# A change to a kernel

A Trainium2 kernel in raw Bass. Each change is traced through the code before it is run; then its result is given, and at the end why.

## The inputs

From the reference program:

~~~python
kernel_name = 'mk_decoder_postln_d2_seqx_r4_229e72'
~~~

The reference program's inputs, by name, type and shape:

~~~text
x: float32 [4, 512, 256]
ctx_1024: float32 [4, 1601, 256]
fside_1xSxS2_0: float32 [1, 512, 1601]
mask_BxS2_if1: int32 [4, 1601]
L0_attn_theta_K: float32 [256, 256]
L0_attn_theta_V: float32 [256, 256]
L0_attn_theta_Q: float32 [256, 256]
L0_attn_W0: float32 [256, 256]
L0_attn_b0: float32 [256]
L0_xattn_W1: float32 [256, 256]
L0_xattn_b1: float32 [256]
L0_xattn_W2: float32 [256, 256]
L0_xattn_b2: float32 [256]
L0_ffn_Wr: float32 [256, 8]
L0_ffn_br: float32 [8]
L0_ffn_Wi: float32 [8, 256, 1024]
L0_ffn_bi: float32 [8, 1024]
L0_ffn_Wg: float32 [8, 256, 1024]
L0_ffn_bg: float32 [8, 1024]
L0_ffn_Wo: float32 [8, 1024, 256]
L0_ffn_bo: float32 [8, 256]
L0_ffn_gamma: float32 [8, 256]
L0_ffn_beta: float32 [8, 256]
L1_attn_w_qkv: float32 [768, 256]
L1_attn_w_out: float32 [256, 256]
L1_xattn_Wq: float32 [256, 256]
L1_xattn_bq: float32 [256]
L1_xattn_Wk: float32 [256, 256]
L1_xattn_bk: float32 [256]
L1_xattn_Wv: float32 [256, 256]
L1_xattn_bv: float32 [256]
L1_xattn_Wo: float32 [256, 256]
L1_xattn_bo: float32 [256]
L1_ffn_ln_gamma: float32 [256]
L1_ffn_ln_beta: float32 [256]
L1_ffn_fc1_q: int32 [256, 1024]
L1_ffn_fc1_scales: float32 [2, 1024]
L1_ffn_fc1_bias: float32 [1024]
L1_ffn_fc2_q: int32 [1024, 256]
L1_ffn_fc2_scales: float32 [8, 256]
L1_ffn_fc2_bias: float32 [256]
~~~

## The kernel

This version passes the check below. Parts that the changes do not touch are left out, as marked.

~~~python
import math
from contextlib import ExitStack
import numpy as np
import concourse.bass as bass
from concourse import mybir
P = 128
B, S, D = 4, 512, 256
T = B * S
NT = T // P
KD = D // P
TPB = S // P
S2 = 1601
NK2 = (S2 + P - 1) // P
F = 1024
NF = F // P
E = 8
# ... lines 17 to 19 left out
F16 = mybir.dt.float16
BF16 = mybir.dt.bfloat16
I32 = mybir.dt.int32
# ... lines 23 to 26 left out
class Norm:
    def __init__(self, ctx, nc, name, X, eps, side=None):
        self.nc, self.X, self.eps = nc, X, eps
        sb = lambda n, s: ctx.enter_context(nc.sbuf_tensor(f"{name}_{n}", s, F32, side=side))
        sem = lambda n: ctx.enter_context(nc.semaphore(f"{name}_{n}"))
# ... lines 32 to 45 left out
    def statistics(self, dve, c, sum_ready, first=0, per=1):
        for t in range(c * TPB, (c + 1) * TPB):
            dve.wait_ge(sum_ready, first + t // per + 1)
# ... lines 49 to 57 left out
    def inverse_deviation(self, pool, c, tiles=None):
        first, end = tiles or (c * TPB, (c + 1) * TPB)
        g = slice(first, end)
        pool.wait_ge(self.mv_ready, end)
# ... lines 62 to 81 left out
    def finish(self, dve, sum_ready, first=0, out=None):
# ... lines 83 to 89 left out
        nc.tensor.matmul(bank, ident, x, start=True, stop=True)
# ... lines 91 to 98 left out
def copy_turned(nc, act, dst, banks, c, turned, copied):
    for h in range(KD):
        act.wait_ge(turned, KD * c + h + 1)
        nc.scalar.activation(dst[:, h, c * S:(c + 1) * S], banks[h][:], ACT.Copy).then_inc(copied, 1)
# ... lines 103 to 105 left out
def phase_ttt(nc, ctx, dram, X, XT, ident, early):
    sb = lambda n, s, dt=F32: ctx.enter_context(nc.sbuf_tensor(f"A_{n}", s, dt))
    sem = lambda n: ctx.enter_context(nc.semaphore(f"A_{n}"))
# ... lines 109 to 126 left out
    loaded, small_loaded, x_loaded = sem("loaded"), sem("small_loaded"), sem("x_loaded")
# ... lines 128 to 163 left out
    with nc.Block() as block:
        @block.sync
        def _(sp):
# ... lines 167 to 176 left out
            sp.dma_start(ident[:], dram["identity"]).then_inc(loaded, 16)
# ... lines 178 to 185 left out
        def _(pe):
            mm = nc.tensor.matmul
# ... lines 188 to 287 left out
            def solve(n):
# ... lines 289 to 294 left out
                mm(banks[2 + n % 2][:, 0:D], YI[:, b, i * P:(i + 1) * P], R[:, n % 2, :], start=True, stop=True).then_inc(u_ready, 1)
# ... lines 296 to 300 left out
            pe.wait_ge(loaded, 16)
# ... lines 302 to 316 left out
        def _(act):
# ... lines 318 to 334 left out
            def place_blocks(b):
                act.wait_ge(cleared, 1)
                act.wait_ge(inv_ready, small_steps - B + b + 1)
                for h, r in enumerate(halves):
                    nc.scalar.activation(full(b, h, h), view(XY[:, b, 1, :])[r], ACT.Copy).then_inc(blocks_placed, 1)
            for n, (m, b) in enumerate(steps):
# ... lines 341 to 344 left out
                nc.scalar.activation(P1[r, n % 4, :], banks[n % 2][r, 0:TPB * HB], ACT.Copy).then_inc(cx_copied, 1)
# ... lines 346 to 350 left out
            for n, (b, i) in enumerate(blocks):
                act.wait_ge(u_ready, n + 1)
                nc.scalar.activation(U[:, b * TPB + i, :], banks[2 + n % 2][:, 0:D], ACT.Copy).then_inc(u_copied, 1)
# ... lines 354 to 469 left out
HALVES = SLOTS // P
TILES = (2 * T + E * (SLOTS - 1)) // SLOTS
COLS = TILES * HALVES
PAIRS = 2 * NT
# ... lines 474 to 476 left out
PIECE = WCOL // PIECES
W_SLOTS = 3
# ... lines 479 to 486 stand in the diff
TABLE_W = max(w.stop for w in TABLE.values())
SPLIT_FROM = 8
# ... lines 489 to 491 left out
RING_SLOTS = 6
PART_SLOTS = 4
# ... lines 494 to 498 left out
class Early:
    def __init__(self, ctx, nc, dram):
        self.nc, self.dram = nc, dram
        sb = lambda n, s, dt=F32: ctx.enter_context(nc.sbuf_tensor(f"early_{n}", s, dt))
        sem = lambda n: ctx.enter_context(nc.semaphore(f"early_{n}"))
        self.G, self.g = sb("G", [P, KD, D]), sb("g", [P, KD])
        self.ctxT, self.bias, self.more = sb("ctxT", [P, 2, S2]), sb("bias", [P, S2]), sb("more", [P, 2, S2])
        self.more_loaded = [sem(f"more_loaded{i}") for i in range(2)]
        self.T_parts, self.q_parts = sb("T_parts", [P, 2, KD, S2], F16), sb("q_parts", [P, 2, KD, S], F16)
        self.T_high, self.T_low, self.asked, self.q_high, self.q_low = (sem(n) for n in ("T_high", "T_low", "asked", "q_high", "q_low"))
        self.w_loaded, self.ctx_loaded, self.bias_loaded = sem("w_loaded"), sem("ctx_loaded"), sem("bias_loaded")
        self.product, self.copied, self.bias_scaled = sem("product"), sem("copied"), sem("bias_scaled")
        self.loaded, self.scaled, self.high, self.low, self.stored = (sem(f"split_{n}") for n in ("loaded", "scaled", "high", "low", "stored"))
    def places(self, W1, W2T, small, W12, free):
# ... lines 513 to 515 left out
        self.parts = free[:, 1, 0:PIECE].bitcast(F16).rearrange("p (a w) -> p a w", a=2)
    def sync(self, sp):
        dram = self.dram
# ... lines 519 to 524 left out
        sp.dma_start(self.bias[:], dram["fside"][0:P]).then_inc(self.bias_loaded, 16)
    def sync_pieces(self, sp, steps_done, steps):
        for n in range(SPLIT_FROM):
            if n:
                sp.wait_ge(self.low, n)
            e, q = divmod(n, PIECES)
            sp.dma_start(self.w, self.dram["w_experts"][e, :, q * PIECE:(q + 1) * PIECE]).then_inc(self.loaded, 16)
# ... lines 532 to 542 left out
    def store(self, sp, n):
        e, q = divmod(n, PIECES)
# ... lines 545 to 556 left out
    def scalar(self, act, banks, kind):
        a = self.nc.scalar.activation
        q = Q_SCALE * float(D) ** -0.5
        for h in range(2):
            act.wait_ge(self.product, 2 * kind + h + 1)
            if kind == 0:
                o = a(self.W12[:, h, :], banks[h][:, 0:D], ACT.Copy)
# ... lines 564 to 570 left out
    def context_high(self, act, k):
        act.wait_ge(self.ctx_loaded, 16 * KD)
        self.nc.scalar.activation(self.T_parts[:, 0, k, :], self.ctxT[:, k, :], ACT.Copy, scale=C_SCALE).then_inc(self.T_high, 1)
# ... lines 574 to 583 left out
    def queries_high(self, act, banks):
        for m in range(KD):
            act.wait_ge(self.asked, m + 1)
            self.nc.scalar.activation(self.q_parts[:, 0, m, :], banks[m][:], ACT.Identity, bias=self.g[:, m:m + 1]).then_inc(self.q_high, 1)
# ... lines 588 to 592 left out
    def scale_bias(self, pool):
        pool.wait_ge(self.bias_loaded, 16)
        self.nc.gpsimd.tensor_scalar(self.bias[:], self.bias[:], S_SCALE, 0.0, ALU.mult, ALU.add).then_inc(self.bias_scaled, 1)
    def piece(self, pool, n, step):
        g = self.nc.gpsimd
        if step == 0:
            pool.wait_ge(self.loaded, 16 * (n + 1))
# ... lines 600 to 608 left out
class Route:
    def __init__(self, ctx, nc, dram, XT):
        self.nc, self.dram, self.XT = nc, dram, XT
        sb = lambda n, s, dt=F32: ctx.enter_context(nc.sbuf_tensor(f"route_{n}", s, dt, side="right"))
        sem = lambda n: ctx.enter_context(nc.semaphore(f"route_{n}"))
# ... lines 614 to 616 left out
        self.loaded, self.x_stored = sem("loaded"), sem("x_stored")
        self.routed, self.logits_ready, self.top_ready = sem("routed"), sem("logits_ready"), sem("top_ready")
        self.index_ready, self.index_known = sem("index_ready"), sem("index_known")
    def sync(self, sp):
        sp.dma_start(self.Wr[:], self.dram["L0_ffn_Wr"]).then_inc(self.loaded, 16)
        sp.dma_start(self.br[:], self.dram["L0_ffn_br"]).then_inc(self.loaded, 16)
        sp.dma_start(self.lanes[:], self.dram["moe_lanes"]).then_inc(self.loaded, 16)
    def tensor(self, pe, c, out, tiles=range(TPB)):
        if c == 0:
            pe.wait_ge(self.loaded, 48)
# ... lines 627 to 631 left out
    def vector(self, dve, c, out, nth=None, first=0, end=TPB):
        v, u, nth, tiles = self.nc.vector, c % 2, c if nth is None else nth, range(first, end)
        dve.wait_ge(self.routed, nth + 1)
        v.tensor_tensor(self.logits[:, u, first:end], out[:, first * E:end * E].rearrange("p (t e) -> p t e", e=E),
                        self.br[:].rearrange("p (a e) -> p a e", a=1).broadcast_to([P, end - first, E]), ALU.add).then_inc(self.logits_ready, 1)
        dve.wait_ge(self.logits_ready, nth + 1)
        for t in tiles:
            v.max(self.top8[:, c * TPB + t, :], self.logits[:, u, t, :]).then_inc(self.top_ready, 1)
        dve.wait_ge(self.top_ready, c * TPB + end)
# ... lines 641 to 644 left out
        dve.wait_ge(self.index_ready, c * TPB + end)
        v.tensor_copy(self.index_f[:, c * TPB + first:c * TPB + end, :], self.index8[:, first:end, 0:2]).then_inc(self.index_known, 1)
# ... lines 647 to 649 left out
        self.first = len(self.jobs)
# ... lines 651 to 671 left out
def phase_cross0(nc, ctx, dram, X, XT, ident, early, route):
    sb = lambda n, s, dt=F32: ctx.enter_context(nc.sbuf_tensor(f"B_{n}", s, dt))
    sem = lambda n: ctx.enter_context(nc.semaphore(f"B_{n}"))
# ... lines 675 to 677 left out
    bias = sb("bias", [P, TPB - 1, S2])
# ... lines 679 to 685 left out
    ring = [ctx.enter_context(nc.psum_tensor(f"B_ring{i}", [P, S], F32)) for i in range(3)]
# ... lines 687 to 689 left out
    last_turned, last_copied = sem("last_turned"), sem("last_copied")
    piece_loaded, w_stored, bias_loaded = sems("piece_loaded", RING_SLOTS), sems("w_stored", PART_SLOTS), sems("bias_loaded", TPB)
# ... lines 692 to 711 left out
    use = {u: r for r, u in enumerate(uses)}
# ... lines 713 to 741 left out
    with nc.Block() as block:
        @block.sync
        def _(sp):
            def load(j):
                job = jobs[j]
                to, signal = place(j), piece_loaded[j % RING_SLOTS]
                if job[0] == "W":
                    e, q = divmod(job[1], PIECES)
                    sp.dma_start(to[:, 0:PIECE], dram["w_experts"][e, :, q * PIECE:(q + 1) * PIECE]).then_inc(signal, 16)
                elif job[0] == "T":
                    sp.dma_start(to, dram["ctxT"][job[1], job[2] * P:(job[2] + 1) * P]).then_inc(signal, 16)
                else:
                    k0, k1 = N_PIECES[job[2]]
                    if k1 < NK2:
                        sp.dma_start(to[:, 0:(k1 - k0) * D].rearrange("p (k d) -> p k d", d=D),
                                     dram["ctx"][job[1], k0 * P:k1 * P].rearrange("(k p) d -> p k d", p=P)).then_inc(signal, 16)
                    else:
                        sp.dma_start(to[0:key_rows(k0), 0:D], dram["ctx"][job[1], k0 * P:S2]).then_inc(signal, 16)
# ... lines 760 to 764 left out
            for j in range(4, len(jobs) + RING_SLOTS):
# ... lines 766 to 771 left out
                if j < 4 + TPB - 1:
                    t = j - 3
                    sp.dma_start(bias[:, t - 1, :], dram["fside"][t * P:(t + 1) * P]).then_inc(bias_loaded[t], 16)
# ... lines 775 to 779 left out
        def _(pe):
            mm = nc.tensor.matmul
            def ring_free(r):
                if r >= 3:
                    pe.wait_ge(ring_high, highs(r - 2))
                    pe.wait_ge(ring_low, lows(r - 2))
                    if routes(r - 2):
                        pe.wait_ge(route.logits_ready, routes(r - 2))
# ... lines 788 to 794 left out
            def scores(n, chunks):
                b, t = divmod(n, TPB)
                if chunks[0] == 0:
                    pe.wait_ge(scores_read, n)
                    if t == 0 and b >= 1:
                        wait_split(pe, pieces.index[("T", b, KD - 1)])
                        pe.wait_ge(ring_low, lows(use[("q", b, KD - 1)] + 1))
                for c in chunks:
                    w = min(S, S2 - c * S)
                    q = 0
                    for k in range(KD):
                        for x, y in ((0, 0), (1, 0), (0, 1)):
                            last = mm(scores_ps[:, c * S:c * S + w], q2_parts[b % 2][:, x, k, t * P:(t + 1) * P],
# ... lines 808 to 811 left out
            def turn_probs(n, g):
                r = use[("p", n, g)]
                ring_free(r)
                for q, kt in enumerate(groups[g]):
                    rows = key_rows(kt)
                    last = nc.tensor.transpose(ring[r % 3][0:rows, q * P:(q + 1) * P], probs[:, n % 2, kt * P:kt * P + rows], ident[:])
                last.then_inc(ring_ready, 1)
            def turn_x(c):
                pe.wait_ge(norm.normed, (c + 1) * TPB)
                for h in range(KD):
                    r = use[("x", c, h)]
                    ring_free(r)
                    for t in range(TPB):
                        last = nc.tensor.transpose(ring[r % 3][:, t * P:(t + 1) * P], X[:, c * TPB + t, h * P:(h + 1) * P], ident[:])
                    last.then_inc(ring_ready, 1)
            def attend(n):
                b, t = divmod(n, TPB)
# ... lines 829 to 832 left out
                pe.wait_ge(ring_low, lows(use[("p", n, 3)] + 1))
                if n >= 2:
                    pe.wait_ge(sum_ready, n - 1)
                for kt in range(NK2):
                    rows = key_rows(kt)
                    for i, (x, y) in enumerate(((0, 0), (1, 0), (0, 1))):
                        last = mm(av_ps[:, n % 2, :], PT[0:rows, n % 2, x, kt, :], N_parts[0:rows, b % 2, y, kt, :],
# ... lines 840 to 843 left out
            for n in range(NT):
                b, t = divmod(n, TPB)
# ... lines 846 to 857 left out
                if t == ROUTE_AT and b >= 1:
                    ring_free(use[("r", b - 1, 0)])
                    pe.wait_ge(ring_high, highs(use[("x", b - 1, KD - 1)] + 1))
                    route.tensor(pe, b - 1, route_ps(b - 1))
                attend(n)
            def turn_last(h, tiles):
                r = use[("x", B - 1, h)]
                for t in tiles:
                    last = nc.tensor.transpose(ring[r % 3][:, t * P:(t + 1) * P], X[:, (B - 1) * TPB + t, h * P:(h + 1) * P], ident[:])
                return last
            pe.wait_ge(norm.normed, NT - 1)
            for h in range(KD):
                ring_free(use[("x", B - 1, h)])
                turn_last(h, range(TPB - 1)).then_inc(last_turned, 1)
            spin(nc, scores_ps[:, 0:S], ident[:], XT[:, 0, 0:S], 1)
            ring_free(use[("r", B - 1, 0)])
            pe.wait_ge(last_copied, 2)
            route.tensor(pe, B - 1, route_ps(B - 1), range(TPB - 1))
            pe.wait_ge(norm.normed, NT)
            for h in range(KD):
                turn_last(h, [TPB - 1]).then_inc(last_turned, 1)
            pe.wait_ge(last_copied, 4)
            route.tensor(pe, B - 1, route_ps(B - 1), [TPB - 1])
            spin(nc, scores_ps[:, 0:S], ident[:], XT[:, 0, 0:S], 1)
        def prob_group(n, g, a):
            k0, k1 = groups[g][0], groups[g][-1] + 1
            r = key_rows(k1 - 1) if k1 - k0 == 1 else P
            bank = ring[use[("p", n, g)] % 3]
            return PT[0:r, n % 2, a, k0:k1, :], bank[0:r, 0:(k1 - k0) * P].rearrange("p (k c) -> p k c", c=P)
        @block.scalar
        def _(act):
            a = nc.scalar.activation
            def split_high(j):
                i = pieces.weights_before(j)
                if jobs[j][0] == "W":
# ... lines 893 to 895 left out
                    a(w_parts[:, i % PART_SLOTS, 0, :], place(j)[:, 0:PIECE], ACT.Copy, scale=W_SCALE).then_inc(high, 1)
                else:
                    (to_high, _), part = halves(jobs[j])
                    wait_landed(act, j)
                    a(to_high, part(place(j)), ACT.Copy, scale=C_SCALE).then_inc(high, 1)
            def queries(b):
                for m in range(KD):
                    r = use[("q", b, m)]
# ... lines 904 to 906 left out
                    a(q2_parts[b % 2][:, 0, m, :], ring[r % 3][:], ACT.Identity, bias=early.g[:, m:m + 1]).then_inc(ring_high, 1)
            def exponentials(n):
                act.wait_ge(max_ready, n + 1)
                a(probs[:, n % 2, :], probs[:, n % 2, :], ACT.Exp, bias=neg_top[:, n % 2:n % 2 + 1], scale=1.0 / S_SCALE,
                  accum_out=total[:, n % 2:n % 2 + 1]).then_inc(probs_ready, 1)
            def round_probs(n, g):
                act.wait_ge(ring_ready, highs(use[("p", n, g)] + 1))
# ... lines 914 to 917 left out
            def normalize(c):
                act.wait_ge(shift_ready, 2 * (c + 1))
                for t in range(c * TPB, (c + 1) * TPB):
                    a(X[:, t, :], X[:, t, :], ACT.Identity, bias=shift[:, t:t + 1], scale=norm.rstd[:, t:t + 1]).then_inc(norm.normed, 1)
# ... lines 922 to 931 stand in the diff
                    act.wait_ge(ring_ready, highs(r + 1))
                    a(XT[:, h, c * S:(c + 1) * S], ring[r % 3][:], ACT.Copy).then_inc(ring_high, 1)
# ... lines 934 to 937 left out
            for n in range(NT):
                b, t = divmod(n, TPB)
# ... lines 940 to 946 left out
                    queries(b + 1)
                if t == NORM_AT and b >= 1:
# ... lines 949 to 956 stand in the diff
            g = nc.gpsimd
            def split(job):
# ... lines 959 to 970 left out
            def scale_bias(t):
                pool.wait_ge(bias_loaded[t], 16)
                x = bias[:, t - 1, :]
# ... lines 974 to 991 left out
        def _(dve):
# ... lines 993 to 1002 left out
            def queries(b):
                for m in range(KD):
                    r = use[("q", b, m)]
                    dve.wait_ge(ring_high, highs(r + 1))
                    v.scalar_tensor_tensor(q2_parts[b % 2][:, 1, m, :], ring[r % 3][:], early.g[:, m:m + 1], q2_parts[b % 2][:, 0, m, :],
                                           ALU.add, ALU.subtract).then_inc(ring_low, 1)
            def maximum(n):
                t, i = n % TPB, slice(n % 2, n % 2 + 1)
# ... lines 1011 to 1018 left out
            def inverse(n):
                i = slice(n % 2, n % 2 + 1)
# ... lines 1021 to 1024 left out
            def rest_probs(n, g):
                dve.wait_ge(ring_high, highs(use[("p", n, g)] + 1))
# ... lines 1027 to 1036 left out
            for n in range(NT):
                b, t = divmod(n, TPB)
# ... lines 1039 to 1054 left out
                if t == ROUTE_AT and b >= 1:
                    route.vector(dve, b - 1, route_ps(b - 1))
                if n > NT - TPB:
                    norm.statistics_of(dve, n - 1, sum_ready)
# ... lines 1059 to 1075 stand in the diff
        self.dram = dram
        self.y_rows = nc.dram_tensor("y_rows", (PAIRS * P + COLS * P, D), F32, kind="Internal").ap()
        self.scattered = [ctx.enter_context(nc.semaphore(f"carried_scattered{i}")) for i in range(N_SLOTS)]
        self.w_loaded = ctx.enter_context(nc.semaphore("carried_w_loaded"))
    def place(self, ctx, nc):
        sb = lambda n, s, dt=F32: ctx.enter_context(nc.sbuf_tensor(f"carried_{n}", s, dt, side="right"))
        self.N, self.target_i = sb("N", [P, N_SLOTS, D]), sb("target_i", [P, COLS], I32)
        self.share = sb("share", [P, 2, NT])
        self.w, self.tri = sb("w", [P, KD, 3 * D]), sb("tri", [P, 2, P], F16)
# ... lines 1085 to 1087 left out
    def all_scattered(self, eng):
        for i in range(N_SLOTS):
            eng.wait_ge(self.scattered[i], 16 * len(range(i, COLS, N_SLOTS)))
def phase_moe(nc, ctx, held, dram, X, XT, ident, gathered, carried, route):
    sb = lambda n, s, dt=F32: ctx.enter_context(nc.sbuf_tensor(f"C_{n}", s, dt))
    ps = lambda n, s: ctx.enter_context(nc.psum_tensor(f"C_{n}", s, F32))
    sem = lambda n: held.enter_context(nc.semaphore(f"C_{n}"))
    sems = lambda n, k: [sem(f"{n}{i}") for i in range(k)]
    y_rows, scattered, N, target_i = carried.y_rows, carried.scattered, carried.N, carried.target_i
    table, prefix = sb("table", [P, TABLE_W]), sb("prefix", [P, 2, P], F16)
    lists = sb("lists", [P, (P + COLS) * GROUP + PAIRS], F16)
    rows_list = lists[:, 0:P * GROUP].rearrange("p (c n) -> p c n", n=GROUP)
    cols_list = lists[:, P * GROUP:(P + COLS) * GROUP].rearrange("p (c n) -> p c n", n=GROUP)
    codes_list = lists[:, (P + COLS) * GROUP:].rearrange("p (g n) -> p g n", n=GROUP)
    bias = sb("bias", [P, E, 2 * NF])
    const = lambda n: table[:, TABLE[n]]
    top8, index_f, share = route.top8, route.index_f, carried.share
    chosen, mask = sb("chosen", [P, 2, E, NT]), sb("mask", [P, E, NT], F16)
    upto, before = sb("upto", [P, E * NT]), sb("before", [P, E * NT])
    count, more, need, ends, shift = sb("count", [P, E]), sb("more", [P, E, E]), sb("need", [P, E]), sb("ends", [P, E]), sb("shift", [P, E])
    ones = sb("ones", [P, E * NT])
# ... lines 1109 to 1117 stand in the diff
    past, expert, expert_i = sb("past", [P, TILES, E]), sb("expert", [P, TILES]), sb("expert_i", [P, TILES], I32)
    W = sb("W", [P, W_SLOTS, 2, WCOL], F16)
    tail, b_cols = sb("tail", [P, W_SLOTS, 3, D]), sb("b_cols", [P, W_SLOTS, 2 * NF])
    xs = sb("xs", [P, X_SLOTS, HALVES, D])
    x_high, x_low = sb("x_high", [P, 2, KD, SLOTS], F16), sb("x_low", [P, 2, KD, SLOTS], F16)
    gelu, gate, h = (sb(n, [P, 2, 2, SLOTS]) for n in ("gelu", "gate", "h"))
    h_high, h_low = sb("h_high", [P, 2, NF, SLOTS], F16), sb("h_low", [P, 2, NF, SLOTS], F16)
# ... lines 1125 to 1127 left out
    small_ps = ps("small", [P, S])
    prefix_ps, total_ps = (small_ps[:, i * P:(i + 1) * P] for i in range(1, 3))
    found_ps = small_ps[:, 3 * P:3 * P + 2 * COLS]
# ... lines 1131 to 1137 stand in the diff
    in_col_ready, rows_known, difference_ready = sem("in_col_ready"), sem("rows_known"), sem("difference_ready")
    source_ready, target_ready, expert_ready, share_ready = sem("source_ready"), sem("target_ready"), sem("expert_ready"), sem("share_ready")
    w_loaded, tail_loaded = sems("w_loaded", W_SLOTS), sems("tail_loaded", W_SLOTS)
# ... lines 1141 to 1143 left out
    y2_ready, base_ready, r_ready = sem("y2_ready"), sem("base_ready"), sem("r_ready")
    stats_ready, mv_ready, ve_ready, rstd_ready = sem("stats_ready"), sem("mv_ready"), sem("ve_ready"), sem("rstd_ready")
    n_ready, g_ready, b_ready = sem("n_ready"), sem("g_ready"), sem("b_ready")
# ... lines 1147 to 1154 stand in the diff
                u = s % W_SLOTS
                e = sp.value_load(expert_i[0:1, s:s + 1], min_val=0, max_val=E - 1)
# ... lines 1157 to 1164 left out
                sp.dma_start(b_cols[:, u], bias[:, ds(e, 1), :].rearrange("p e j -> p (e j)")).then_inc(tail_loaded[u], 16)
            carried.load_weights(sp)
        @block.tensor
# ... lines 1168 to 1174 stand in the diff
            mm(prefix_ps, prefix[:, 0, :], flat, start=True, stop=True).then_inc(counted, 1)
            spin(nc, y_ps[0][:].rearrange("p a s -> p (a s)"), ident[:], XT[:, 0, 0:S], 7)
            pe.wait_ge(part_ready, 1)
# ... lines 1178 to 1186 stand in the diff
                if s >= 1:
                    pe.wait_ge(x_low_ready, s)
# ... lines 1189 to 1192 left out
            def first(s, j):
# ... lines 1194 to 1199 left out
                for i in range(2):
                    parts = [(k, a, x) for k in range(KD) for a, x in ((0, x_high), (0, x_low), (1, x_high))]
                    for q, (k, a, x) in enumerate(parts):
                        at_w = (i * KD + k) * F + j * P
                        last = mm(y_ps[n % Y_BANKS][:, i, :], W[:, u, a, at_w:at_w + P], x[:, s % 2, k, :],
                                  start=(q == 0), stop=(q == len(parts) - 1))
                last.then_inc(y_ready, 1)
            def second(s, q):
# ... lines 1208 to 1210 left out
                for j in range(NF):
# ... lines 1212 to 1214 left out
                    for i, (hp, a) in enumerate(((h_high, 0), (h_high, 1), (h_low, 0))):
                        last = mm(y2_ps[q][:], hp[:, s % 2, j, q * P:(q + 1) * P], W[:, u, a, at_w:at_w + D],
# ... lines 1217 to 1220 left out
            for s in range(TILES + 1):
                if s < TILES:
                    first(s, 0)
                    first(s, 1)
                if s >= 1:
                    second(s - 1, 0)
                if s < TILES:
                    first(s, 2)
# ... lines 1229 to 1232 left out
                if s < TILES:
                    for j in range(3, NF):
                        first(s, j)
        @block.scalar
        def _(act):
            act.wait_ge(in_col_ready, 1)
            nc.scalar.activation(found[:, :, 0], in_col[:], ACT.Copy, scale=const("part")).then_inc(part_ready, 1)
            act.wait_ge(difference_ready, 1)
            nc.scalar.activation(share[:, 1, :], share[:, 1, :], ACT.Exp).then_inc(exp_ready, 1)
            def round_x(s):
# ... lines 1243 to 1245 left out
                nc.scalar.activation(x_high[:, s % 2], xT_ps[:], ACT.Copy).then_inc(x_high_ready, 1)
            def gates(s, j):
                n, u = s * NF + j, s % W_SLOTS
                pair, i = divmod(n, 2)
# ... lines 1250 to 1254 left out
                nc.scalar.activation(gelu[:, pair % 2, i, :], y_ps[n % Y_BANKS][:, 0, :], ACT.Gelu, bias=b_cols[:, u, j:j + 1],
                                     scale=1.0 / W_SCALE).then_inc(gelu_ready, 1)
                nc.scalar.activation(gate[:, pair % 2, i, :], y_ps[n % Y_BANKS][:, 1, :], ACT.Tanh, bias=b_cols[:, u, NF + j:NF + j + 1],
                                     scale=0.5 / W_SCALE).then_inc(gate_ready, 1)
            def round_h(s, q):
# ... lines 1260 to 1263 left out
                nc.scalar.activation(h_high[:, s % 2, 2 * q:2 * q + 2, :], h[:, pair % 2], ACT.Copy).then_inc(h_high_ready, 1)
# ... lines 1265 to 1283 left out
        def _(pool):
            g = nc.gpsimd
            g.memset(neg_half[:], -0.5).then_inc(const_ready, 1)
            g.memset(eps[:], 1e-12).then_inc(const_ready, 1)
            g.memset(ones[:], 1.0).then_inc(const_ready, 1)
            pool.wait_ge(const_ready, 3)
            def gather(s):
                if s == 0:
                    pool.wait_ge(route.x_stored, 16 * B)
# ... lines 1293 to 1332 left out
        def _(dve):
            v = nc.vector
            wide = lambda ap, *shape: ap.broadcast_to([P, *shape])
# ... lines 1336 to 1341 left out
            dve.wait_ge(route.index_known, B + 1)
            for k in range(2):
                done(v.tensor_tensor(chosen[:, k], wide(route.lanes[:].rearrange("p (e a) -> p e a", a=1), E, NT),
# ... lines 1345 to 1352 stand in the diff
            settled()
            done(v.tensor_tensor(before[:], upto[:], total_ps, ALU.subtract))
            settled()
            upto_e, before_e = (x[:].rearrange("p (e t) -> p e t", t=NT) for x in (upto, before))
# ... lines 1357 to 1362 stand in the diff
            done(v.tensor_reduce(need[:], more[:], AX_X, ALU.add))
            settled()
            done(v.tensor_tensor_scan(ends[:], need[:], ones[:, 0:E], 0.0, ALU.add, ALU.mult))
            settled()
            done(v.tensor_tensor(need[:], ends[:], need[:], ALU.subtract))
            done(v.tensor_tensor(past[:], wide(const("tiles").rearrange("p (s a) -> p s a", a=1), TILES, E),
                                 wide(ends[:].rearrange("p (a e) -> p a e", a=1), TILES, E), ALU.is_ge))
            settled()
            done(v.scalar_tensor_tensor(shift[:], need[:], float(SLOTS), before_e[:, :, 0], ALU.mult, ALU.subtract))
# ... lines 1372 to 1377 stand in the diff
                done(v.tensor_tensor(at_k[:, k], chosen[:, k], at[:], ALU.mult))
            settled()
            done(v.tensor_reduce(slot[:].rearrange("p (k t) -> p k t", k=2), at_k[:].rearrange("p k e t -> p k t e"), AX_X, ALU.add))
            settled()
            done(v.tensor_copy(slot_i[:], slot[:]))
            settled()
            done(v.tensor_scalar(col_row_i[:, 0], slot_i[:], 7, None, ALU.arith_shift_right))
            done(v.tensor_scalar(col_row_i[:, 1], slot_i[:], P - 1, None, ALU.bitwise_and))
# ... lines 1386 to 1399 stand in the diff
            settled()
            done(v.scalar_tensor_tensor(source[:], code[:], float(P), found_ps[:, 0:COLS], ALU.mult, ALU.add))
# ... lines 1402 to 1405 left out
            done(v.tensor_scalar(empty[:], found_ps[:, COLS:], 0.0, None, ALU.is_equal))
# ... lines 1407 to 1491 left out
        self.loaded, self.early, self.stored = loaded, early, stored
# ... lines 1493 to 1495 left out
        sb = lambda n, s, dt=F32: ctx.enter_context(nc.sbuf_tensor(f"{name}_{n}", s, dt))
# ... lines 1497 to 1513 left out
        for sem, count in self.stored:
# ... lines 1515 to 1523 left out
class Heads:
# ... lines 1525 to 1542 left out
        self.ring = 18
        sb = lambda n, s, dt=F32: ctx.enter_context(nc.sbuf_tensor(f"{name}_{n}", s, dt))
        ps = lambda n, s, dt=F32: ctx.enter_context(nc.psum_tensor(f"{name}_{n}", s, dt))
        sem = lambda n: ctx.enter_context(nc.semaphore(f"{name}_{n}"))
# ... lines 1547 to 1604 left out
        through = [item for item in self.walk() if item[0] in "MBRT"]
# ... lines 1606 to 1621 left out
        last = max(k for k in range(self.n_scores) if k % self.ring == i)
# ... lines 1623 to 1642 left out
    def maxima_of(self, pe, n, m):
        g, i, p, qt, c = self.max_parts(m)
        slot = g % self.slots
        if i == 0:
            pe.wait_ge(self.places.loaded[slot], self.turn_of(g) * self.places.loads)
        if n >= 2:
            pe.wait_ge(self.read, n - 1)
        bank, k0 = self.max_ps[n % 2], c * (self.cw - 1)
# ... lines 1651 to 1675 left out
    def scores_of(self, pe, s):
        g, first, w = self.op_parts(s)
# ... lines 1678 to 1690 left out
    def bias_scores(self, pe, s):
        g, first, w = self.op_parts(s)
# ... lines 1693 to 1737 left out
    def copy_sums(self, act, g):
# ... lines 1739 to 1741 left out
        self.nc.scalar.activation(self.av[:], self.av_ps[:], ACT.Copy).then_inc(self.av_copied, 1)
# ... lines 1743 to 1745 left out
        before = self.tiles_before(g, i + w - 1)
# ... lines 1747 to 1777 left out
    def copy_rows(self, dve, n, g):
# ... lines 1779 to 1781 left out
        self.nc.vector.tensor_copy(self.neg_rows[:, g % 2, :], self.max_ps[n % 2][0:STRIPS * 2 * TPB, 0, 0:P // 2].bitcast(F16)).then_inc(self.read, 1)
    def divide(self, dve, n, g):
# ... lines 1784 to 1788 left out
        v.tensor_tensor(self.ATT[:, :, g * STRIPS * DH:(g + 1) * STRIPS * DH].rearrange("p t (u d) -> p t u d", d=DH), token[:, :, :, 0:DH],
                        self.inv[:].rearrange("p t (u a) -> p t u a", a=1).broadcast_to([P, TPB, STRIPS, DH]), ALU.mult).then_inc(self.read, 1)
# ... lines 1791 to 1803 left out
class OutProjection:
    def __init__(self, ctx, nc, name, X, XT, ATT, ident, WoT, bias, side=None):
        self.nc, self.X, self.XT, self.ATT, self.ident, self.WoT, self.bias, self.name = nc, X, XT, ATT, ident, WoT, bias, name
        sem = lambda n: ctx.enter_context(nc.semaphore(f"{name}_{n}"))
        sb = lambda n, shape: ctx.enter_context(nc.sbuf_tensor(f"{name}_{n}", shape, F32, side=side))
        self.norm = Norm(ctx, nc, f"{name}_norm", X, LN_EPS, side)
        self.loaded, self.turned, self.copied = sem("loaded"), sem("turned"), sem("copied")
# ... lines 1811 to 1813 left out
        if bias is not None:
            self.bo, self.bv = sb("bo", [P, D]), sb("bv", [P, KD])
            self.shift_ready, self.bias_ready, self.based = sem("shift_ready"), sem("bias_ready"), sem("based")
# ... lines 1817 to 1820 left out
    def sync(self, sp):
        sp.dma_start(self.W[:], self.WoT.rearrange("(k p) d -> p k d", p=P)).then_inc(self.loaded, 16)
        if self.bias is not None:
            bo, bv = self.bias
            sp.dma_start(self.bo[:], bo.partition_broadcast(P)).then_inc(self.loaded, 16)
            sp.dma_start(self.bv[:], bv).then_inc(self.loaded, 16)
# ... lines 1827 to 1835 left out
    def shift(self, pe):
        pe.wait_ge(self.loaded, self.need)
# ... lines 1838 to 1840 left out
    def project(self, pe, c):
        pe.wait_ge(self.copied, KD * (c + 1))
        if c == 0:
            pe.wait_ge(self.loaded, self.need)
            if self.bias is not None:
                pe.wait_ge(self.bias_ready, 1)
# ... lines 1847 to 1877 left out
    def shifted(self, dve):
        dve.wait_ge(self.shift_ready, 1)
        self.nc.vector.tensor_tensor(self.bo[:], self.out_ps[0][:, 0, :], self.bo[:], ALU.add).then_inc(self.bias_ready, 1)
    def base(self, pool, c):
        pool.wait_ge(self.bias_ready, 1)
        x = self.X[:, c * TPB:(c + 1) * TPB, :]
        self.nc.gpsimd.tensor_tensor(x, x, self.bo[:].rearrange("p (a d) -> p a d", a=1).broadcast_to([P, TPB, D]), ALU.add).then_inc(self.based, 1)
# ... lines 1885 to 1899 left out
class FeedForwardWeights:
    def __init__(self, ctx, nc, dram, XT, dst, loaded, stored):
        self.nc, self.dst, self.loaded, self.stored = nc, dst, loaded, stored
        sem = lambda n: ctx.enter_context(nc.semaphore(f"W_{n}"))
        self.src = ((dram["L1_ffn_fc2_q"], dram["L1_ffn_fc2_scales"]), (dram["L1_ffn_fc1_q"], dram["L1_ffn_fc1_scales"]))
        self.q, self.w = XT[:, 0, :], XT[:, 1, :]
        self.parts = ctx.enter_context(nc.sbuf_tensor("W_parts", [P, 2, KD * F], F16, side="right"))
        self.shifted, self.scaled, self.high, self.low = (sem(n) for n in ("shifted", "scaled", "high", "low"))
    def load(self, pool, i):
# ... lines 1909 to 1912 left out
        pool.dma_start(self.q.bitcast(I32).rearrange("p (k f) -> p k f", f=width), q.rearrange("(k p) f -> p k f", p=P)).then_inc(self.loaded, 16)
        pool.dma_start(self.w.rearrange("p (k f) -> p k f", f=width), scales.partition_broadcast(P)).then_inc(self.loaded, 16)
    def split(self, pool, i):
        g = self.nc.gpsimd
        pool.wait_ge(self.loaded, 32 * (i + 1))
        g.tensor_scalar(self.q, self.q.bitcast(I32), -128.0, 1.0, ALU.add, ALU.mult).then_inc(self.shifted, 1)
# ... lines 1919 to 1941 left out
class LastStart:
    def __init__(self, ctx, nc, dram, X, XT, ATT, ident, weights):
        sb = lambda n, s, dt=F32: ctx.enter_context(nc.sbuf_tensor(f"F_{n}", s, dt, side="right"))
        sem = lambda n: ctx.enter_context(nc.semaphore(f"F_{n}"))
        self.nc, self.dram, self.X, self.XT, self.ATT, self.ident, self.weights = nc, dram, X, XT, ATT, ident, weights
        self.after = OutProjection(ctx, nc, "Eo", X, XT, ATT, ident, dram["cross_WoT"], (dram["bo"], dram["bv"]), "right")
# ... lines 1948 to 1953 left out
        self.after.turn_ps = [banks[0][:, h, :] for h in range(KD)]
        self.after.out_ps = [banks[1][:, i, :].rearrange("p (q d) -> p q d", d=D) for i in range(2)]
# ... lines 1956 to 1969 left out
    def tensor(self, pe, item):
# ... lines 1971 to 1975 left out
        if kind == "project":
            j = at[0]
            pe.wait_ge(self.after.copied, KD * (2 * j // TPB + 1))
            pe.wait_ge(self.after.bias_ready, 1)
# ... lines 1980 to 1996 left out
        v, after = self.nc.vector, self.after
# ... lines 1998 to 2032 left out
        after, norm_in = self.after, self.norm_in
# ... lines 2034 to 2074 left out
def phase_self(nc, ctx, dram, X, XT, ident, ATT, carried, loaded):
    qd, kd = (nc.dram_tensor(f"D_{n}", (3, UNITS, DH, S), F16, kind="Internal").ap() for n in ("qd", "kd"))
# ... lines 2077 to 2082 left out
    with ExitStack() as own:
        sb = lambda n, s, dt=F32: own.enter_context(nc.sbuf_tensor(f"D_{n}", s, dt))
        sem = lambda n: own.enter_context(nc.semaphore(f"D_{n}"))
# ... lines 2086 to 2103 left out
        with nc.Block(no_gpsimd_drain=True) as block:
# ... lines 2105 to 2123 left out
            def _(pe):
                mm = nc.tensor.matmul
# ... lines 2126 to 2155 left out
            def _(act):
                def high(b, n):
# ... lines 2158 to 2160 left out
                    nc.scalar.activation(parts[:, n, 0, :], banks[n][:], ACT.Copy, scale=factor[items[n][0]]).then_inc(high_ready[n], 1)
# ... lines 2162 to 2168 left out
                nc.scalar.activation(w_high[:], w[:], ACT.Copy, scale=W_SCALE).then_inc(w_high_ready, 1)
# ... lines 2170 to 2244 left out
def phase_cross1(nc, ctx, last, dram, X, XT, ident, ATT, weight_parts, loaded, weights_moved):
    qd = nc.dram_tensor("E_qd", (2 * 3, UNITS, DH // 2, S), F16, kind="Internal").ap()
    kd = nc.dram_tensor("E_kd", (2 * 3, UNITS, DH // 2, S2), F16, kind="Internal").ap()
# ... lines 2248 to 2269 left out
    with ExitStack() as own:
        sb = lambda n, s, dt=F32: own.enter_context(nc.sbuf_tensor(f"E_{n}", s, dt))
        sem = lambda n: own.enter_context(nc.semaphore(f"E_{n}"))
# ... lines 2273 to 2283 left out
        after = OutProjection(own, nc, "Do", X, XT, ATT, ident, dram["self_WoT"], None)
# ... lines 2285 to 2297 left out
        with nc.Block(no_gpsimd_drain=True) as block:
            @block.sync
            def _(sp):
# ... lines 2301 to 2325 left out
                def store(p):
                    b, n, c0, w = part_of(p)
                    if n is not None:
                        sp.wait_ge(row_ready, n + 1)
                        sp.dma_start(mask_rows[b, :, :, c0:c0 + w], mask_row[:, n % 2:n % 2 + 1, 0:w].broadcast_to([1, 2, w])).then_inc(row_stored[n % 2], 16)
                    sp.wait_ge(low_ready, p + 1)
                    dst, first, last = (qd, slice(2, 6), slice(0, 2)) if n is None else (kd, slice(0, 4), slice(4, 6))
# ... lines 2333 to 2346 left out
            def _(pe):
                mm = nc.tensor.matmul
# ... lines 2349 to 2389 left out
            def _(act):
# ... lines 2391 to 2399 left out
                def row(n):
# ... lines 2401 to 2404 left out
                    nc.scalar.activation(mask_row[:, n % 2, 0:w], keep[0:1, n % 2, 0:w], ACT.Copy, bias=-MASK, scale=MASK / SCALE).then_inc(row_ready, 1)
# ... lines 2406 to 2444 left out
            def _(dve):
# ... lines 2446 to 2455 left out
                for n in range(ITEMS):
                    b, kn, c0, w = part_of(n)
                    bias = bq if kn is None else bk
# ... lines 2459 to 2494 left out
def phase_last(nc, ctx, dram, X, XT, ident, ATT, weight_parts, out, start):
    sb = lambda n, s, dt=F32: ctx.enter_context(nc.sbuf_tensor(f"F_{n}", s, dt))
    ps = lambda n, s: ctx.enter_context(nc.psum_tensor(f"F_{n}", s, F32))
    sem = lambda n: ctx.enter_context(nc.semaphore(f"F_{n}"))
# ... lines 2499 to 2502 left out
    after, norm_in, gamma, beta, HT, HT_parts = start.after, start.norm_in, start.gamma, start.beta, start.HT, start.HT_parts
# ... lines 2504 to 2513 left out
    with nc.Block() as block:
# ... lines 2515 to 2525 left out
        def _(pe):
            mm = nc.tensor.matmul
# ... lines 2528 to 2575 left out
        def _(act):
            def turn(c):
                for h in range(KD):
# ... lines 2579 to 2581 left out
                    nc.scalar.activation(HT[:, c % 2, h, :], turn_ps[h][:], ACT.Identity,
                                         bias=beta[:, h:h + 1], scale=gamma[:, h:h + 1]).then_inc(copied, 1)
                act.wait_ge(copied, KD * (c + 1))
                nc.scalar.copy(HT_parts[:, c, 0], HT[:, c % 2]).then_inc(ht_high, 1)
            def sigmoid(n):
# ... lines 2587 to 2589 left out
                nc.scalar.activation(sig[:, n % 2, :], y1_ps[n % 2][:], ACT.Sigmoid, bias=b1[:, n % NF:n % NF + 1]).then_inc(sig_ready, 1)
# ... lines 2591 to 2693 left out
def lay_out(a, columns):
# ... lines 2695 to 2713 left out
    moe_table = np.concatenate([np.broadcast_to(parts[n], (P, w.stop - w.start)) for n, w in TABLE.items()], axis=1).astype(np.float32)
    moe_lists = np.tile(np.concatenate([np.repeat(np.arange(P), GROUP), np.repeat(np.arange(COLS), GROUP), np.arange(PAIRS) + 1]), (P, 1)).astype(np.float16)
    moe_prefix = np.stack([i < j, np.ones((P, P), bool)], axis=1).astype(np.float16)
# ... lines 2717 to 2753 left out
def build_program(nc, dram, out):
    with ExitStack() as ctx:
        X = ctx.enter_context(nc.sbuf_tensor("X", [P, NT, D], F32))
        XT = ctx.enter_context(nc.sbuf_tensor("XT", [P, KD, T], F32))
# ... lines 2758 to 2762 left out
        self_loaded, cross_loaded = ([ctx.enter_context(nc.semaphore(f"{name}_loaded{i}")) for i in range(slots)] for name, slots in (("Dh", 4), ("Eh", 3)))
        weights_moved = [ctx.enter_context(nc.semaphore(f"W_{n}")) for n in ("loaded", "stored")]
        carried = Carried(ctx, nc, dram)
        routed = ExitStack()
        route = Route(routed, nc, dram, XT)
# ... lines 2768 to 2798 left out
    arrays, dram = {}, {}
# ... lines 2800 to 2802 left out
        dram[name] = nc.dram_tensor(f"in_{name}_dram", v.shape, mybir.dt.from_np(v.dtype), kind="ExternalInput").ap()
# ... lines 2804 to 2807 left out
~~~

## The check

Each version is built for the chip and then run in the instruction-level simulator with its race detector on. The run must end, and the outputs must be finite and agree with the reference within bounds. A version can fail by a data race, a semaphore race, a deadlock, NaN or inf, wrong values, a read of memory that it has not written, or a refusal by the build. The simulator fills memory that was never written with NaN and refuses most reads of bytes that still belong to an earlier tile.

## Change 1, to the kernel above

~~~diff
--- before.py
+++ after.py
@@ -479,8 +479,10 @@
 X_SLOTS = 4
 N_SLOTS = 4
 Y_BANKS = 4
-GROUP = 8
-ROW_GROUPS = PAIRS // GROUP
+GROUP = 2
+SETS = PAIRS // GROUP
+ROW_GROUPS = 4
+ROW_SETS = SETS // ROW_GROUPS
 TABLE = {}
 for _name, _width in (("steps", E), ("tiles", TILES), ("part", 1), ("spare", COLS)):
     TABLE[_name] = slice(sum(w.stop - w.start for w in TABLE.values()), sum(w.stop - w.start for w in TABLE.values()) + _width)
@@ -922,10 +924,10 @@
             def store_rows(c):
                 act.wait_ge(norm.normed, (c + 1) * TPB)
                 act.dma_start(dram["x_rows"][c * S:(c + 1) * S].rearrange("(t p) d -> p t d", p=P), X[:, c * TPB:(c + 1) * TPB, :]).then_inc(route.x_stored, 16)
-            def turned_last(n, first, end):
-                r = use[("x", B - 1, 0)]
-                act.wait_ge(last_turned, 2 * n + 1)
-                a(XT[:, 0, (B - 1) * S + first * P:(B - 1) * S + end * P], ring[r % 3][:, first * P:end * P], ACT.Copy).then_inc(last_copied, 1)
+            def turned_last(h, n, first, end):
+                r = use[("x", B - 1, h)]
+                act.wait_ge(last_turned, 2 * n + h + 1)
+                a(XT[:, h, (B - 1) * S + first * P:(B - 1) * S + end * P], ring[r % 3][:, first * P:end * P], ACT.Copy).then_inc(last_copied, 1)
             def turned_x(c):
                 for h in range(KD):
                     r = use[("x", c, h)]
@@ -949,8 +951,9 @@
                     normalize(b - 1)
                 if t == TURN_AT and b >= 1:
                     turned_x(b - 1)
-            turned_last(0, 0, TPB - 1)
-            turned_last(1, TPB - 1, TPB)
+            turned_last(0, 0, 0, TPB - 1)
+            for h in range(KD):
+                turned_last(h, 1, TPB - 1, TPB)
             store_rows(B - 1)
         @block.gpsimd
         def _(pool):
@@ -1059,17 +1062,14 @@
             dve.wait_ge(norm.rstd_ready, B)
             for t in range(NT - TPB, NT - 1):
                 norm.normalize_of(dve, t)
-            def turned_last(n, first, end):
-                r = use[("x", B - 1, KD - 1)]
-                dve.wait_ge(last_turned, 2 * n + 2)
-                v.tensor_copy(XT[:, KD - 1, (B - 1) * S + first * P:(B - 1) * S + end * P], ring[r % 3][:, first * P:end * P]).then_inc(last_copied, 1)
             add(NT - 1)
             norm.statistics_of(dve, NT - 1, sum_ready)
-            turned_last(0, 0, TPB - 1)
+            r = use[("x", B - 1, KD - 1)]
+            dve.wait_ge(last_turned, 2)
+            v.tensor_copy(XT[:, KD - 1, (B - 1) * S:NT * P - P], ring[r % 3][:, 0:S - P]).then_inc(last_copied, 1)
             dve.wait_ge(norm.rstd_ready, B + 1)
             norm.normalize_of(dve, NT - 1)
             route.vector(dve, B - 1, route_ps(B - 1), B - 1, 0, TPB - 1)
-            turned_last(1, TPB - 1, TPB)
             route.vector(dve, B - 1, route_ps(B - 1), B, TPB - 1, TPB)
 class Carried:
     def __init__(self, ctx, nc, dram):
@@ -1109,9 +1109,9 @@
     at, at_k = sb("at", [P, E, NT]), sb("at_k", [P, 2, E, NT])
     slot = sb("slot", [P, PAIRS])
     slot_i = sb("slot_i", [P, PAIRS], I32)
-    col_row_i, col_row = sb("col_row_i", [P, 2, PAIRS], I32), sb("col_row", [P, 2, ROW_GROUPS, GROUP], F16)
-    in_row, in_col = sb("in_row", [P, ROW_GROUPS, P, GROUP], F16), sb("in_col", [P, ROW_GROUPS, COLS, GROUP], F16)
-    found = sb("found", [P, ROW_GROUPS, 2, COLS, GROUP], F16)
+    col_row_i, col_row = sb("col_row_i", [P, 2, PAIRS], I32), sb("col_row", [P, 2, SETS, GROUP], F16)
+    in_row, in_col = sb("in_row", [P, SETS, P, GROUP], F16), sb("in_col", [P, SETS, COLS, GROUP], F16)
+    found = sb("found", [P, SETS, 2, COLS, GROUP], F16)
     code, empty = sb("code", [P, COLS]), sb("empty", [P, COLS])
     source, target = sb("source", [P, COLS]), sb("target", [P, COLS])
     source_i = sb("source_i", [P, COLS], I32)
@@ -1131,7 +1131,8 @@
     y_ps = [ps(f"y{i}", [P, 2, SLOTS]) for i in range(Y_BANKS)]
     xT_ps = ps("xT", [P, KD, SLOTS])
     y2_ps = [ps(f"y2{i}", [P, D]) for i in range(HALVES)]
-    loaded, bias_ready, const_ready = sem("loaded"), sem("bias_ready"), sem("const_ready")
+    prefix_loaded, table_loaded, bias_loaded, lists_loaded = (sem(f"{n}_loaded") for n in ("prefix", "table", "bias", "lists"))
+    bias_ready, const_ready = sem("bias_ready"), sem("const_ready")
     r_step, exp_ready, mask_ready, part_ready = sem("r_step"), sem("exp_ready"), sem("mask_ready"), sem("part_ready")
     counted, in_row_ready, found_ready = sem("counted"), sem("in_row_ready"), sem("found_ready")
     found_coded = sem("found_coded")
@@ -1147,8 +1148,8 @@
     with nc.Block(no_gpsimd_drain=True) as block:
         @block.sync
         def _(sp):
-            for t, n in ((prefix, "moe_prefix"), (table, "moe_table"), (bias, "moe_bias"), (lists, "moe_lists")):
-                sp.dma_start(t[:], dram[n]).then_inc(loaded, 16)
+            for t, n, signal in ((prefix, "moe_prefix", prefix_loaded), (table, "moe_table", table_loaded), (bias, "moe_bias", bias_loaded), (lists, "moe_lists", lists_loaded)):
+                sp.dma_start(t[:], dram[n]).then_inc(signal, 16)
             sp.wait_ge(expert_ready, 1)
             sp.wait_ge(bias_ready, 1)
             for s in range(TILES):
@@ -1168,7 +1169,7 @@
         def _(pe):
             mm = nc.tensor.matmul
             spin(nc, y_ps[0][:].rearrange("p a s -> p (a s)"), ident[:], XT[:, 0, 0:S], 1)
-            pe.wait_ge(loaded, 64)
+            pe.wait_ge(prefix_loaded, 16)
             pe.wait_ge(mask_ready, 1)
             flat = mask[:].rearrange("p e t -> p (e t)")
             mm(total_ps, prefix[:, 1, :], flat, start=True, stop=True)
@@ -1178,9 +1179,9 @@
             pe.wait_ge(found_coded, 1)
             for g in range(ROW_GROUPS):
                 pe.wait_ge(in_row_ready, g + 1)
-                for n in range(GROUP):
-                    last = mm(found_ps, in_row[:, g, :, n], found[:, g].rearrange("p a c n -> p (a c) n")[:, :, n],
-                              start=(g == 0 and n == 0), stop=(g == ROW_GROUPS - 1 and n == GROUP - 1))
+                for n in range(g * PAIRS // ROW_GROUPS, (g + 1) * PAIRS // ROW_GROUPS):
+                    q, i = divmod(n, GROUP)
+                    last = mm(found_ps, in_row[:, q, :, i], found[:, q].rearrange("p a c n -> p (a c) n")[:, :, i], start=(n == 0), stop=(n == PAIRS - 1))
             last.then_inc(found_ready, 1)
             def turn(s):
                 pe.wait_ge(gathered[s % X_SLOTS], 16 * HALVES * (s // X_SLOTS + 1))
@@ -1345,8 +1346,6 @@
                                      wide(index_f[:, :, k].rearrange("p (a t) -> p a t", a=1), E, NT), ALU.is_equal))
             settled()
             v.tensor_tensor(mask[:], chosen[:, 0], chosen[:, 1], ALU.add).then_inc(mask_ready, 1)
-            dve.wait_ge(loaded, 64)
-            v.tensor_scalar(bias[:, :, NF:], bias[:, :, NF:], 0.5, None, ALU.mult).then_inc(bias_ready, 1)
             dve.wait_ge(const_ready, 3)
             dve.wait_ge(counted, 1)
             done(v.tensor_tensor_scan(upto[:], total_ps, ones[:], 0.0, ALU.add, ALU.mult))
@@ -1357,6 +1356,7 @@
             done(v.tensor_tensor(count[:], upto_e[:, :, NT - 1], before_e[:, :, 0], ALU.subtract))
             done(v.tensor_tensor(at[:].rearrange("p e t -> p (e t)"), prefix_ps, before[:], ALU.add))
             settled()
+            dve.wait_ge(table_loaded, 16)
             done(v.tensor_tensor(more[:], wide(count[:].rearrange("p (e a) -> p e a", a=1), E, E),
                                  wide(const("steps").rearrange("p (a j) -> p a j", a=1), E, E), ALU.is_gt))
             settled()
@@ -1372,6 +1372,8 @@
             done(v.tensor_reduce(expert[:], past[:], AX_X, ALU.add))
             settled()
             v.tensor_scalar(expert_i[:], expert[:], float(E - 1), None, ALU.min).then_inc(expert_ready, 1)
+            dve.wait_ge(bias_loaded, 16)
+            v.tensor_scalar(bias[:, :, NF:], bias[:, :, NF:], 0.5, None, ALU.mult).then_inc(bias_ready, 1)
             done(v.tensor_tensor(at[:], at[:], wide(shift[:].rearrange("p (e a) -> p e a", a=1), E, NT), ALU.add))
             settled()
             for k in range(2):
@@ -1386,14 +1388,17 @@
             settled()
             v.tensor_copy(col_row[:].rearrange("p i g n -> p i (g n)"), col_row_i[:]).then_inc(rows_known, 1)
             dve.wait_ge(rows_known, 1)
-            by_group = lambda x, c: x.rearrange("p g (a n) -> p g a n", a=1).broadcast_to([P, ROW_GROUPS, c, GROUP])
-            v.tensor_tensor(in_col[:], cols_list.rearrange("p (a c) n -> p a c n", a=1).broadcast_to([P, ROW_GROUPS, COLS, GROUP]),
+            dve.wait_ge(lists_loaded, 16)
+            by_group = lambda x, c: x.rearrange("p g (a n) -> p g a n", a=1).broadcast_to([P, SETS, c, GROUP])
+            v.tensor_tensor(in_col[:], cols_list.rearrange("p (a c) n -> p a c n", a=1).broadcast_to([P, SETS, COLS, GROUP]),
                             by_group(col_row[:, 0], COLS), ALU.is_equal).then_inc(in_col_ready, 1)
             for g in range(ROW_GROUPS):
                 if g == 2:
                     dve.wait_ge(in_col_ready, 1)
                     v.tensor_tensor(found[:, :, 1], in_col[:], by_group(codes_list, COLS), ALU.mult).then_inc(found_coded, 1)
-                v.tensor_tensor(in_row[:, g], rows_list, wide(col_row[:, 1, g].rearrange("p (a n) -> p a n", a=1), P, GROUP),
+                q = slice(g * ROW_SETS, (g + 1) * ROW_SETS)
+                v.tensor_tensor(in_row[:, q], rows_list.rearrange("p (a c) n -> p a c n", a=1).broadcast_to([P, ROW_SETS, P, GROUP]),
+                                col_row[:, 1, q].rearrange("p g (a n) -> p g a n", a=1).broadcast_to([P, ROW_SETS, P, GROUP]),
                                 ALU.is_equal).then_inc(in_row_ready, 1)
             dve.wait_ge(found_ready, 1)
             done(v.tensor_scalar(code[:], found_ps[:, COLS:], -1.0, 0.0, ALU.add, ALU.max))
~~~

### Trace

1. Diff in order.
 - GROUP 8→2; SETS and ROW_SETS are new; `lists` and its slices change shape.
 - ACT's `turned_last` takes `h`, and ACT now copies both halves of the last tile: ring banks, `XT`, `last_turned`, `last_copied`.
 - DVE loses `turned_last`. It keeps one copy of the first three tiles of h=1.
 - `col_row`, `in_row`, `in_col` and `found` are indexed by SETS.
 - `loaded` is split into `prefix_loaded`, `table_loaded`, `bias_loaded` and `lists_loaded`, on both the SP and PE sides.
 - The PE match loop is re-indexed.
 - On DVE, the bias halving moves below `expert_ready`, the table and lists waits are new, and `in_row` is built four sets at a time.

2. Sizes. NT = 16, so PAIRS = 32, SETS = 16, ROW_GROUPS = 4 and ROW_SETS = 4. `y_ps` of [P, 2, SLOTS] suits SLOTS = 256; then TILES = 6136 // 256 = 23 and COLS = 46. `lists` is (128+46)*2+32 = 380 elements. The host array repeats by the same GROUP and ends with `np.arange(PAIRS) + 1`, also 348+32 = 380. `codes_list` becomes [P,16,2]. It shrinks from 1424 elements. `in_row` remains 16*128*2 = 4096 elements, as 4*128*8 was. Space does not grow.

3. Does the match loop cover each pair once, after its `in_row` is written? For g=0, n runs 0..7, so q = 0..3; DVE's first write is sets 0..3. For g=2, n = 16..23 and q = 8..11. For g=3, n = 24..31 and q = 12..15. `start` is at n=0, `stop` at n=31. Pair 17 is q=8, i=1, and `(g n)` flattening puts pair 17 there in `col_row` and `codes_list`. The wait `in_row_ready, g + 1` matches one increment per g. `found[:, :, 1]` is written at g=2, and PE waits `found_coded, 1` before any matmul; DVE needs nothing from PE there, so no cycle arises.

4. Operand shapes. `in_row[:, q]` is [P,4,128,2]; `rows_list` broadcasts over 4 and `col_row` over 128, giving three free dims. That is the same form as the `in_col` operation, whose `by_group` operand has free dims sets, 46 and 2. All are fp16 in SBUF starting at partition 0, so no differing start quadrants arise on VectorE.

5. Split load semaphores. PE reads `prefix` after `prefix_loaded, 16`. DVE's first printed table read is `const("steps")`, directly after `table_loaded, 16`; `const("tiles")` comes later. ACT reads `const("part")` after `in_col_ready`, which DVE raises after the table wait. `cols_list`, `rows_list` and `codes_list` follow `lists_loaded, 16`. Each DMA has its own semaphore, so 16 means that one has landed. Any use of the old `loaded` in left-out lines cannot be judged.

6. Moved bias halving. SP waits `expert_ready, 1`, then `bias_ready, 1`. DVE raises both in that order after `bias_loaded, 16`, and all four loads are issued before SP's waits. The DMAs read `bias` only after the halving. No deadlock follows.

7. `last_turned` and `last_copied` by hand. PE's transposes raise `last_turned` to 1 (h=0) and 2 (h=1). ACT waits 0+0+1 = 1, DVE waits 2, and each adds one to `last_copied`: 2. PE passes `last_copied, 2`, routes tiles 0..2, waits `normed, NT`, then transposes tile 3: values 3 and 4. ACT waits 2+0+1 = 3 and 2+1+1 = 4, adding two: 4. ACT's second pair cannot fire before PE passed 2, so counts are unambiguous. DVE's columns `(B - 1) * S:NT * P - P` are 1536..1920, 384 wide, matching `0:S - P`.

8. Ring banks of these copies. While ACT reads h=0's tile 3, PE may write h=1's tile 3, but each h has its own use number and hence another of the three banks, given consecutive uses (the list is left out). DVE's earlier h=1 read is behind `last_copied, 2`. These are ordered.

9. What did the removed DVE call `turned_last(1, TPB - 1, TPB)` order besides its data? Before, DVE ran `route.vector(... 0, TPB - 1)`, then that copy, whose increment brought `last_copied` to 4. `route.vector` reads `out` = `route_ps(B - 1)` in a `tensor_tensor`, and `dve.wait_ge(self.logits_ready, nth + 1)` holds DVE until it completes. So PE's `last_copied, 4` also proved that the PSUM read was over.

10. After the change both late increments come from ACT. PE runs `pe.wait_ge(last_copied, 4)`, then `route.tensor(pe, B - 1, route_ps(B - 1), [TPB - 1])`, writing tile 3's logits. The chain behind 4 is: DVE `normalize_of(NT - 1)` raises `normed` to 16, PE transposes, ACT copies. DVE's read of `route_ps(B - 1)` comes after `normalize_of` in DVE's program, so it is on no branch of that chain.

11. Does another line close it? `ring_free(use[("r", B - 1, 0)])` runs before the first routing. It concerns older ring users. `logits_ready` is waited for in `ring_free` only, with r-2 uses. The printed head of `route.tensor` waits only when `c == 0`; here c = 3. Lines 627 to 631 are left out and are not assumed to hold a wait. DVE's second `route.vector` waits `routed` 5, which orders PE before DVE, the other direction.

12. Are the accesses in conflict although columns differ? DVE reads `out[:, 0:24]`, and the second routing pass supplies the columns DVE reads next, 24..32, of the same `out`. Those are in the same 2 KiB bank and the same quadrants. The Trainium skill's PSUM page says a TensorE write and a VectorE read in one bank and quadrant collide even at disjoint columns, and calls for a semaphore guard by bank. Likely timing favours DVE, which needs only `routed` 4 while PE goes through transposes and ACT copies; that is chance, not an order.

13. Remaining: `store_rows(B - 1)` still follows ACT's copies and reads X after `normed`; `Route.logits` tile slices are disjoint and written by DVE alone. Neither adds a fault.

14. Weighing: the regrouping and split loads trace clean. The one fault is the lost order between DVE's read of the first three tiles' logits and PE's write of the last tile's logits in the same PSUM bank. A detector working from semaphores should report it on any schedule; one working from actual overlap or bytes could miss it, as could a wait in the left-out routing lines. The forecast is a data race of the PSUM bank kind.

Verdict before the run: it fails with a data race (chance of passing: 25 in 100).

### Result

The version failed with a data race.

~~~text
PsumBankConflict: PSUM bank conflict (core 0): PE WRITE(B_ring0) and the earlier DVE READ(B_ring0) both use PSUM bank 4, partitions 0-31, and nothing orders them: the earlier instruction is DVE instruction #446 and engine PE is only synchronized with DVE instructions through #445.
Prior Instruction I-4526 : DVE TensorTensor wait:S[route_routed]>=4 out=[dt.float32@route_logits_set+32:[[64, 128], [1, 24]]] in=[dt.float32@B_ring0_set:[[512, 128], [1, 24]], dt.float32@route_br_set:[[8, 128], [0, 3], [1, 8]]] op=AluOpType.add  update:S[route_logits_ready]++1
Current Instruction I-3565 :  PE Matmult wait:S[B_last_copied]>=4 out=[dt.float32@B_ring0_set+24:[[512, 128], [1, 8]]] in=[dt.float32@route_Wr_set:[[16, 128], [1, 8]], dt.float32@XT_set+1920:[[4096, 128], [1, 128]]] start_tensor_calc=True stop_tensor_calc=False tile_size=(128, 128) tile_position=(0, 0) 
~~~

## Trying a fix

Steps 9 to 12 found this. The earlier DVE TensorTensor, #446, is the first `route.vector` after `routed` 4, reading 24 columns of B_ring0; PE's write at +24 waits only `B_last_copied` 4. The message confirms PE knows DVE through #445 only. A repair must order that read first, by waiting `logits_ready` for B.

~~~diff
--- before.py
+++ after.py
@@ -880,4 +880,5 @@
                 turn_last(h, [TPB - 1]).then_inc(last_turned, 1)
             pe.wait_ge(last_copied, 4)
+            pe.wait_ge(route.logits_ready, B)
             route.tensor(pe, B - 1, route_ps(B - 1), [TPB - 1])
             spin(nc, scores_ps[:, 0:S], ident[:], XT[:, 0, 0:S], 1)
~~~

`route.vector` raises `logits_ready` once per call, and the call with `nth` = 3 makes it 4, on the very instruction that reads the bank. That call needs only `routed` 4 and `normed` work that precede the new wait, so no cycle forms. The fifth increment follows PE's second routing, so the count cannot be reached by it. What remains is a fault hidden later, in `phase_moe` or in left-out lines; the printed ones trace clean. Chance of passing: 88 in 100.

The patched version passed the check.

The run confirms that the wait for `route.logits_ready` at B restores the missing order. The patched version was not run on a chip. The patch cures the fault and gives up only the overlap of that read with the second routing, which one bank does not allow; all of the change stays. Returning the late h=1 copy to DVE would also mend it, but would undo that part.

## Why change 1 failed

The rule that decides the case is that accesses of two engines to one PSUM bank and quadrant must be ordered even when their columns are disjoint. It comes from the Trainium skill's PSUM page. Before the change, DVE held at `dve.wait_ge(self.logits_ready, nth + 1)` and only then made its late copy, so the count on `last_copied` proved the read complete too. On a chip an actual overlap raises PSUM_COLLISION and spoils the read. PE first needs transposes and ACT copies, so overlap seems unlikely; not run.

The trace in hindsight. The forecast before the run was right, and steps 9 to 12 decided it. One clause of step 6 is false: DVE raises `expert_ready` before `dve.wait_ge(bias_loaded, 16)`, and only `bias_ready` comes after that wait. Its conclusion of no deadlock still holds. In step 11, the clause that `logits_ready` is waited for in `ring_free` only is right for PE's printed waits alone: DVE waits for it in `route.vector`, as step 9 quotes.

Recounted: 380 and 1424 elements, both of `lists` (`codes_list` keeps its 32), 23 tiles, 46 columns, `last_turned` 1 to 4, `routed` 4 then 5; all hold. Step 8 rested on the left-out use list, and steps 5 and 11 set aside left-out lines. The result settles step 11's doubt: no unseen line orders PE behind that read. It also confirms the shared bank and the column range 0..24, with PE's write starting at column 24. Step 13 named no second fault, and the patched version passes with the regrouping and split loads unchanged.

To carry over. When a copy that raises a shared semaphore moves to another engine, list every earlier access on the old engine that the semaphore also proved complete. Check each of them against the waiter's accesses after the wait, unless something else orders the two. In SBUF compare at least the bytes; in PSUM, between two engines, compare bank and quadrant, not column, and count reads as well as writes.
